# A change to a kernel

A Trainium2 kernel in Tile for eight cores. Each change is traced through the code before it is run; then its result is given, and at the end why.

## The inputs

From the reference program:

~~~python
kernel_name = 'mk_seq_preln_d1_jaxref_r8_404764'
~~~

The reference program's inputs, by name, type and shape, before any split over the cores:

~~~text
L0_attn_hidden_states: bfloat16 [2, 2048, 128]
L0_attn_rel_pos: bfloat16 [1]
L0_attn_Wq: bfloat16 [128, 128]
L0_attn_Wk: bfloat16 [128, 128]
L0_attn_Wv: bfloat16 [128, 128]
L0_attn_Wo: bfloat16 [128, 128]
L0_ffn_Wg: bfloat16 [128, 8]
L0_ffn_W1: bfloat16 [8, 128, 256]
L0_ffn_W2: bfloat16 [8, 256, 128]
~~~

## The kernel

This version passes the check below.

~~~python
import numpy as np
import ml_dtypes
import concourse.bass as bass
from concourse import mybir
from concourse.masks import make_identity
N_HEADS = 8
SEG = 512
NT = 4
EPS = 1e-5
A = mybir.AluOpType
F = mybir.ActivationFunctionType
AX = mybir.AxisListType
BF = mybir.dt.bfloat16
FP = mybir.dt.float32
def input_shard_spec():
    return {"L0_attn_hidden_states": ("core_a", ("core_b", "hbm"), None)}
def _tables():
    gamma = 1.0 - np.exp2(-5.0 - np.arange(N_HEADS, dtype=np.float64))
    i = np.arange(64)
    diff = i[None, :] - i[:, None]
    amask = np.zeros((2, 64, 4, 64))
    for g in range(4):
        for par in range(2):
            amask[par, :, g, :] = np.where(diff >= 0, 0.25 * gamma[2 * g + par] ** np.maximum(diff, 0), 0.0)
    gh = np.repeat(gamma, 16)
    t = np.arange(SEG)
    kdec = gh[None, None, :] ** (-(128 * np.arange(NT)[None, :, None] + np.arange(128)[:, None, None] + 1.0))
    qdec = 0.25 * gh[:, None] ** (t[None, :] + 1.0)
    par_row = (np.arange(128) // 16) % 2
    smask = (par_row[:, None] == (np.arange(32) // 16)[None, :]).astype(np.float64)
    kt_ = np.concatenate([kdec.reshape(128, -1), smask], axis=1)
    qt_ = np.concatenate([qdec, amask.reshape(128, -1)], axis=1)
    coef = np.zeros((8, 128, 8, 128))
    for p in range(8):
        for r in range(8):
            if r // 4 == p // 4 and r < p:
                coef[p, np.arange(128), r, np.arange(128)] = gh ** (SEG * (p - r))
    return [a.astype(ml_dtypes.bfloat16) for a in (kt_, qt_, coef.reshape(8, 128, 1024))]
def kernel(tc, ins, outs):
    nc = tc.nc
    E = mybir.EngineType
    with tc.sbuf_pool(name="sb", bufs=1) as sb, tc.psum_pool(name="ps", bufs=2) as ps, tc.manual_schedule(
            engines={E.PE, E.DVE, E.Activation, E.Pool, E.SP}):
        allst = sb.tile([128, 8, 32], BF, name="allst")
        ev = [sb.tile([128, 8, 256], BF, name=f"ev{h}") for h in range(2)]
        with tc.collective(replica_groups=[list(range(8))], shared_outs=[allst[:], ev[0][:], ev[1][:]], sems=3) as cc:
            _body(tc, nc, ins, outs[0], sb, ps, cc, allst, ev)
def _body(tc, nc, ins, out, sb, ps, cc, allst, ev):
    x = ins["L0_attn_hidden_states"]
    kt_np, qt_np, ct_np = _tables()
    ktab = nc.inline_tensor(kt_np)
    qtab = nc.inline_tensor(qt_np)
    ctab = nc.inline_tensor(ct_np)
    V, S, G, T = nc.vector, nc.scalar, nc.gpsimd, nc.tensor
    if True:
        def bank(tag, dt=FP):
            return ps.tile([128, 512], dt, name="bank" + tag, tag=tag, bufs=4 if tag == "A" else 2)
        xb = sb.tile([128, NT, 128], BF, name="xb")
        nc.sync.dma_start(out=xb[:], in_=x[0].rearrange("(n p) d -> p n d", p=128))
        wr = sb.tile([128, 3, 128], BF, name="wr")
        nc.sync.dma_start(out=wr[:, 0, :], in_=ins["L0_attn_Wk"][:, :])
        nc.sync.dma_start(out=wr[:, 1, :], in_=ins["L0_attn_Wv"][:, :])
        kta = sb.tile([128, 544], BF, name="kta")
        nc.sync.dma_start(out=kta[:], in_=ktab[:, :])
        kdec = kta[:, 0:512]
        smask = kta[:, 512:544]
        nc.sync.dma_start(out=wr[:, 2, :], in_=ins["L0_attn_Wq"][:, :])
        wo = sb.tile([128, 128], BF, name="wo")
        nc.sync.dma_start(out=wo[:], in_=ins["L0_attn_Wo"][:, :])
        wg = sb.tile([128, 8], BF, name="wg")
        nc.sync.dma_start(out=wg[:], in_=ins["L0_ffn_Wg"][:, :])
        qta = sb.tile([128, 768], BF, name="qta")
        nc.sync.dma_start(out=qta[:], in_=qtab[:, :])
        qdec = qta[:, 0:512]
        amask = qta[:, 512:768].rearrange("p (g c) -> p g c", g=4)
        w1 = sb.tile([128, 8, 128, 2], BF, name="w1")
        w2 = sb.tile([128, 8, 2, 128], BF, name="w2")
        nc.sync.dma_start(out=w1[:].rearrange("p e q k -> p e (q k)"), in_=ins["L0_ffn_W1"].rearrange("e d h -> d e h"))
        w2f = w2[:].rearrange("p e k d -> p e (k d)")
        w2d = ins["L0_ffn_W2"].rearrange("e (p k) d -> p e (k d)", k=2)
        for z in range(2):
            nc.sync.dma_start(out=w2f[:, 4 * z:4 * z + 4, :], in_=w2d[:, 4 * z:4 * z + 4, :])
        pid = nc.sync.partition_id()
        diag = sb.tile([128, 8, 128], BF, name="diag")
        nc.sync.dma_start(out=diag[:].rearrange("p r m -> p (r m)"),
                          in_=ctab[bass.ds(pid, 1), :, :].rearrange("o p r -> p (o r)"))
        xp = sb.tile([128, 2, 256], BF, name="xp")
        nc.sync.dma_start(out=xp[:], in_=x[0].rearrange("(h p k) d -> p h (k d)", h=2, k=2))
        S.preload_act_table_set("natural_log_exp_and_others")
        idb = sb.tile([128, 128], BF, name="idb")
        make_identity(nc, idb[:])
        ones = sb.tile([128, 1], BF, name="ones")
        G.memset(ones[:], 1.0 / 128)
        epsc = sb.tile([128, 1], FP, name="epsc")
        G.memset(epsc[:], EPS)
        vd = sb.tile([128, 8, 128], BF, name="vd")
        zt = sb.tile([128, 512], BF, name="zt")
        V.memset(zt[:], 0.0)
        V.memset(vd[:], 0.0)
        cmat = sb.tile([128, 128], BF, name="cmat")
        V.tensor_scalar(cmat[:], idb[:], -1.0 / 128, None, op0=A.add)
        wke = sb.tile([128, 2, 128], BF, name="wke")
        G.memset(wke[:], 0.0)
        def warm(n, cols=512):
            wbk = bank("B")
            for _ in range(n):
                T.matmul(wbk[:, 0:cols], zt[:, 0:128], zt[:, 0:cols], start=True, stop=True)
        warm(6)
        st = sb.tile([128, NT, 6], FP, name="st")
        mv = sb.tile([128, NT, 2], FP, name="mv")
        lnv = sb.tile([128, NT], FP, name="lnv")
        rs1 = sb.tile([128, NT], FP, name="rs1")
        xn = sb.tile([128, NT, 128], BF, name="xn")
        xt = sb.tile([128, 512], BF, name="xt")
        xr = sb.tile([128, 512], BF, name="xr")
        for par in range(2):
            G.tensor_copy(wke[:, par, :].rearrange("p (g r e) -> p g r e", g=4, r=2)[:, :, par, :],
                          wr[:, 0, :].rearrange("p (g r e) -> p g r e", g=4, r=2)[:, :, par, :])
        xrp = bank("B", BF)
        for n in range(NT):
            T.transpose(xrp[:, n * 128:(n + 1) * 128], xb[:, n, :], idb[:])
        warm(1)
        for h in range(2):
            hs = slice(2 * h, 2 * h + 2)
            for n in (2 * h, 2 * h + 1):
                V.bn_stats(st[:, n, :], xb[:, n, :])
            for n in (2 * h, 2 * h + 1):
                V.bn_aggr(mv[:, n, :], st[:, n, :])
            S.activation(lnv[:, hs], mv[:, hs, 1], F.Ln, bias=epsc[:])
            S.activation(rs1[:, hs], lnv[:, hs], F.Exp, scale=-0.5)
        S.copy(xr[:], xrp[:, 0:512])
        kd = sb.tile([128, NT, 128], BF, name="kd")
        vn = sb.tile([128, NT, 128], BF, name="vn")
        gw = bank("A")
        gwt = bank("A", BF)
        xtp = [bank("A", BF), bank("A", BF)]
        for h in range(2):
            for k in range(2):
                n = 2 * h + k
                V.tensor_scalar(xn[:, n, :], xb[:, n, :], mv[:, n, 0:1], rs1[:, n:n + 1], op0=A.subtract, op1=A.mult)
        kb = [bank("C"), bank("B")]
        vb = [bank("C"), bank("B")]
        def xnt(h):
            for k in range(2):
                T.transpose(xtp[h][:, k * 128:(k + 1) * 128], xn[:, 2 * h + k, :], idb[:])
            S.copy(xt[:, 256 * h:256 * h + 256], xtp[h][:, 0:256])
        def kv(h):
            for k in range(2):
                ns = slice(h * 256 + k * 128, h * 256 + k * 128 + 128)
                T.matmul(kb[h][:, k * 128:k * 128 + 128], xt[:, ns], wr[:, 0, :], start=True, stop=True)
            for k in range(2):
                ns = slice(h * 256 + k * 128, h * 256 + k * 128 + 128)
                T.matmul(vb[h][:, k * 128:k * 128 + 128], xt[:, ns], wr[:, 1, :], start=True, stop=True)
            hs = slice(2 * h, 2 * h + 2)
            V.tensor_tensor(kd[:, hs, :].rearrange("p n d -> p (n d)"), kb[h][:, 0:256], kdec[:, 256 * h:256 * h + 256], op=A.mult)
            S.copy(vn[:, hs, :].rearrange("p n d -> p (n d)"), vb[h][:, 0:256])
        wgx = sb.tile([128, 16], BF, name="wgx")
        wgo = sb.tile([128, 16], BF, name="wgo")
        wot = sb.tile([128, 128], BF, name="wot")
        wsum = sb.tile([128, 1], FP, name="wsum")
        wob = sb.tile([128, 1], BF, name="wob")
        T.matmul(gw[:, 0:8], cmat[:], wg[:], start=True, stop=True)
        T.transpose(gwt[:, 0:128], wo[:], idb[:])
        V.tensor_reduce(wsum[:], wo[:], axis=AX.X, op=A.add)
        V.tensor_scalar(wob[:], wsum[:], -1.0 / 128, None, op0=A.mult)
        xnt(0)
        xnt(1)
        kv(0)
        kv(1)
        S.copy(wgx[:, 0:8], gw[:, 0:8])
        kt2 = sb.tile([128, 8, 2, 64], BF, name="kt2")
        ktb = []
        for par in range(2):
            ktb.append(bank("A"))
            T.matmul(ktb[par][:], wke[:, par, :], xt[:], start=True, stop=True)
        qtb = bank("A")
        T.matmul(qtb[:], wr[:, 2, :], xt[:], start=True, stop=True)
        q = sb.tile([128, 512], BF, name="q")
        S.copy(kt2[:, :, 0, :], ktb[0][:].rearrange("p (c j) -> p c j", c=8))
        V.tensor_copy(kt2[:, :, 1, :], ktb[1][:].rearrange("p (c j) -> p c j", c=8))
        S.copy(q[:], qtb[:])
        S.copy(wot[:], gwt[:, 0:128])
        V.tensor_tensor(wgx[:, 8:16], gw[:, 0:8], wgx[:, 0:8], op=A.subtract)
        for cp in range(2):
            rows = slice(64, 128)
            src = slice(64 * cp, 64 * cp + 64)
            G.tensor_copy(vd[rows].rearrange("p (n c) (g r e) -> p n c g r e", c=2, g=4, r=2)[:, :, cp, :, 1, :],
                          vn[src].rearrange("p n (g r e) -> p n g r e", g=4, r=2)[:, :, :, 1, :])
        qd = sb.tile([128, 512], BF, name="qd")
        G.tensor_tensor(qd[:], q[:], qdec, op=A.mult)
        cgs = [slice(32 * g, 32 * g + 32) for g in range(4)]
        s4 = bank("C")
        for n in range(NT):
            for g in range(4):
                T.matmul(s4[cgs[g], 0:32], kd[:, n, cgs[g]], vn[:, n, cgs[g]], start=(n == 0), stop=(n == NT - 1),
                         tile_position=(0, 32 * g))
        lst = sb.tile([128, 32], BF, name="lst")
        V.tensor_tensor(lst[:], s4[:, 0:32], smask, op=A.mult)
        inc0 = cc.remote_dma_broadcast_einops(allst[:], lst[:], remote_sem=cc.sems[0], repeat="R p f -> S p R f")
        cc.wait_inc(cc.sems[0], inc0, acquire=[allst[:]])
        tb = bank("C")
        for n in range(3):
            for g in range(4):
                T.matmul(tb[cgs[g], n * 32:n * 32 + 32], kd[:, n, cgs[g]], vn[:, n, cgs[g]], start=True, stop=True,
                         tile_position=(0, 32 * g))
        for n in range(NT):
            for g in range(4):
                T.matmul(tb[cgs[g], 96 + n * 32:128 + n * 32], kd[0:64, n, cgs[g]], vn[0:64, n, cgs[g]], start=True,
                         stop=True, tile_position=(0, 32 * g))
        ssb = sb.tile([128, 7, 32], BF, name="ssb")
        V.tensor_tensor(ssb[:], tb[:, 0:224].rearrange("p (m c) -> p m c", m=7),
                        smask.unsqueeze(1).to_broadcast([128, 7, 32]), op=A.mult)
        gw2 = bank("A")
        ab = [bank("A") for _ in range(4)]
        att = sb.tile([128, 4, 8, 64], BF, name="att")
        raw = sb.tile([128, 2, 8, 64], BF, name="raw")
        am = [amask[:, g, :].unsqueeze(1).to_broadcast([128, 8, 64]) for g in range(4)]
        for g in range(4):
            for c in range(8):
                T.matmul(ab[g][:, c * 64:c * 64 + 64], kt2[cgs[g], c, :, :].rearrange("p a j -> p (a j)"),
                         q[cgs[g], c * 64:c * 64 + 64], start=True, stop=True, tile_position=(32 * g, 0))
            if g == 1:
                T.matmul(gw2[:, 0:8], wot[:], wgx[:, 0:8], start=True, stop=False)
                T.matmul(gw2[:, 0:8], wot[:], wgx[:, 8:16], start=False, stop=True)
        for g in range(2):
            V.tensor_tensor(att[:, g], ab[g][:].rearrange("p (c i) -> p c i", c=8), am[g], op=A.mult)
        for cp in range(2):
            rows = slice(0, 64)
            src = slice(64 * cp, 64 * cp + 64)
            S.copy(vd[rows].rearrange("p (n c) (g r e) -> p n c g r e", c=2, g=4, r=2)[:, :, cp, :, 0, :],
                   vn[src].rearrange("p n (g r e) -> p n g r e", g=4, r=2)[:, :, :, 0, :])
        for g in range(2):
            S.copy(raw[:, g].rearrange("p c i -> p (c i)"), ab[2 + g][:])
        S.copy(wgo[:, 0:8], gw2[:, 0:8])
        for g in range(2, 4):
            V.tensor_tensor(att[:, g], raw[:, g - 2], am[g], op=A.mult)
        V.tensor_tensor(wgo[:, 8:16], gw2[:, 0:8], wgo[:, 0:8], op=A.subtract)
        gb = bank("C")
        x2p = [bank("A"), bank("A")]
        for n in range(NT):
            h, k = n // 2, n % 2
            T.matmul(gb[:, n * 16:n * 16 + 16], xr[:, h * 256 + k:h * 256 + 256:2], wgx[:], start=(n == 0), stop=False)
        for h in range(2):
            T.matmul(x2p[h][:, 0:256], cmat[:], xr[:, 256 * h:256 * h + 256], start=True, stop=False)
        warm(2)
        ob = [bank("B"), bank("B")]
        def av(g):
            for c in range(8):
                T.matmul(ob[c // 4][cgs[g], (c % 4) * 64:(c % 4) * 64 + 64], vd[:, c, cgs[g]], att[:, g, c, :],
                         start=(c % 4 == 0), stop=False, tile_position=(0, 32 * g))
        def inter(gs, w, lo, hi, last=False):
            h = lo // 256
            for g in gs:
                T.matmul(ob[h][cgs[g], lo - 256 * h:hi - 256 * h], w[cgs[g], :], qd[cgs[g], lo:hi], start=False, stop=last,
                         tile_position=(32 * g, 32 * g))
        def inter_states(gs):
            inter(gs, ssb[:, 0, :], 128, 256)
            for n in range(2):
                inter(gs, ssb[:, n, :], 256, 512)
            inter(gs, ssb[:, 2, :], 384, 512)
            for n in range(NT):
                inter(gs, ssb[:, 3 + n, :], n * 128 + 64, n * 128 + 128)
        av(0)
        av(1)
        inter_states((0, 1))
        av(2)
        sip = bank("A")
        for r in range(8):
            T.matmul(sip[:, 0:32], diag[:, r, :], allst[:, r, :], start=(r == 0), stop=(r == 7))
        sin = sb.tile([128, 32], BF, name="sin")
        V.tensor_copy(sin[:], sip[:, 0:32])
        av(3)
        inter_states((2, 3))
        for h in range(2):
            inter(range(4), sin[:], 256 * h, 256 * h + 256, last=True)
        o = sb.tile([128, 512], BF, name="o")
        S.copy(o[:, 0:256], ob[0][:, 0:256])
        V.tensor_copy(o[:, 256:512], ob[1][:, 0:256])
        x2b = sb.tile([128, 2, 256], BF, name="x2b")
        x2q = sb.tile([128, 2, 256], BF, name="x2q")
        for h in range(2):
            hs = slice(256 * h, 256 * h + 256)
            T.matmul(x2p[h][:, 0:256], wo[:], o[:, hs], start=False, stop=False)
            T.matmul(x2p[h][:, 0:256], wob[:, 0:1].to_broadcast([128, 128]), o[:, hs], start=False, stop=True)
            S.copy(x2b[:, h, :], x2p[h][:, 0:256])
        for n in range(NT):
            h, k = n // 2, n % 2
            T.matmul(gb[:, n * 16:n * 16 + 16], o[:, h * 256 + k:h * 256 + 256:2], wgo[:], start=False, stop=(n == NT - 1))
        ops = bank("C")
        yb3 = [bank("B"), bank("B"), bank("C")]
        cw = sb.tile([128, 2, 8, 2], FP, name="cw")
        t4 = [128, NT]
        t48 = [128, NT, 8]
        def tl(shape, name):
            return sb.tile(shape, FP, name=name)
        l2, g2, r22, den, rd = [tl(t4, "g" + str(i)) for i in range(5)]
        lg, zc, zs, mx, ex, sel, selw, selu, ew, exu = [tl(t48, "h" + str(i)) for i in range(10)]
        def bc(a):
            return a.unsqueeze(2).to_broadcast(t48)
        def gate():
            V.tensor_reduce(lg[:], gb[:, 0:64].rearrange("p (n l e) -> p n e l", n=NT, l=2), axis=AX.X, op=A.add)
            V.tensor_tensor(x2q[:, 0, :], x2b[:, 0, :], x2b[:, 0, :], op=A.mult)
            V.max(mx[:, 0, :], lg[:, 0, :])
            V.max(mx[:, 1, :], lg[:, 1, :])
            V.tensor_tensor(x2q[:, 1, :], x2b[:, 1, :], x2b[:, 1, :], op=A.mult)
            V.max(mx[:, 2, :], lg[:, 2, :])
            V.max(mx[:, 3, :], lg[:, 3, :])
            V.tensor_tensor(zc[:], lg[:], bc(mx[:, :, 0]), op=A.subtract)
            V.tensor_tensor(sel[:], lg[:], bc(mx[:, :, 1]), op=A.is_ge)
            V.tensor_scalar(selw[:], sel[:], 1e-8, None, op0=A.add)
            yield
            for n in range(NT):
                h, k = n // 2, n % 2
                T.matmul(gb[:, 64 + n:65 + n], x2q[:, h, k:256:2], ones[:], start=True, stop=True)
            S.activation(l2[:], gb[:, 64:68], F.Ln, bias=epsc[:])
            S.activation(g2[:], l2[:], F.Exp, scale=-0.5)
            S.activation(r22[:], l2[:], F.Exp, scale=-1.0)
            yield
            V.tensor_tensor(zs[:], zc[:], bc(g2[:]), op=A.mult)
            V.tensor_tensor(selu[:], sel[:], bc(r22[:]), op=A.mult)
            S.activation(ex[:], zs[:], F.Exp)
            yield
            V.tensor_tensor(ew[:], ex[:], selw[:], op=A.mult)
            V.tensor_tensor(exu[:], ex[:], selu[:], op=A.mult)
            V.tensor_reduce(den[:], ew[:], axis=AX.X, op=A.add)
            V.reciprocal(rd[:], den[:])
            V.tensor_tensor(cw[:].rearrange("p h e k -> p h k e"),
                            exu[:].rearrange("p (h k) e -> p h k e", h=2),
                            rd[:].rearrange("p (h k) -> p h k", h=2).unsqueeze(3).to_broadcast([128, 2, 2, 8]), op=A.mult)
            yield
        steps = [(h, e) for h in range(2) for e in range(8)]
        rsq = {}
        ybs = {}
        ycs = {}
        def s_w1(s):
            h, e = steps[s]
            hb = bank("A")
            for k in range(2):
                T.matmul(hb[:, k * 256:k * 256 + 256], w1[:, e, :, k], x2b[:, h, :], start=True, stop=True)
            r = sb.tile([128, 512], BF, name="r", tag="r", bufs=8)
            S.activation(r[:], hb[:], F.Relu)
            rsq[s] = r
        def s_sq(s):
            r2 = sb.tile([128, 512], BF, name="r2", tag="r2", bufs=8)
            eng = G if s in POOL_SQ else V
            eng.tensor_tensor(r2[:], rsq[s][:], rsq[s][:], op=A.mult)
            rsq[s] = r2
        def s_w2(s):
            h, e = steps[s]
            if e % 2 == 0:
                ybs[s // 2] = yb3[s // 2 % 3]
            yb = ybs[s // 2]
            for k in range(2):
                c0 = ((e % 2) * 2 + k) * 128
                for hh in range(2):
                    T.matmul(yb[:, c0:c0 + 128], rsq[s][:, hh * 256 + k:hh * 256 + 256:2], w2[:, e, hh, :],
                             start=(hh == 0), stop=(hh == 1))
        def s_yc(s):
            h, e = steps[s]
            yb = ybs[s // 2]
            if e % 2 == 1:
                yc = sb.tile([128, 4, 128], BF, name="yc", tag="yc", bufs=2)
                V.tensor_tensor(yc[:], yb[:].rearrange("p (a d) -> p a d", a=4),
                                cw[:, h, e - 1:e + 1, :].rearrange("p e k -> p (e k)").unsqueeze(2).to_broadcast([128, 4, 128]), op=A.mult)
                ycs[s // 2] = yc
        def s_sum(p):
            h, ep = p // 4, p % 4
            for de in range(2):
                T.matmul(ops[:, h * 256:h * 256 + 256], idb[:], ycs[p][:, 2 * de:2 * de + 2, :].rearrange("p a d -> p (a d)"),
                         start=False, stop=(ep == 3 and de == 1))
        def s_attn(h):
            for k in range(2):
                n = 2 * h + k
                T.matmul(ops[:, h * 256 + k * 128:h * 256 + k * 128 + 128], o[:, h * 256 + k:h * 256 + 256:2], wo[:], start=(k == 0), stop=False)
        def s_fin(h):
            fin = sb.tile([128, 256], BF, name=f"fin{h}")
            V.tensor_tensor(fin[:], ops[:, h * 256:h * 256 + 256], xp[:, h, :], op=A.add)
            inc = cc.remote_dma_broadcast_einops(ev[h][:], fin[:], remote_sem=cc.sems[1 + h],
                                                 repeat="R p f -> S p R f")
            cc.wait_inc(cc.sems[1 + h], inc, acquire=[ev[h][:]])
            od = out.rearrange("b (s h p k) d -> h p (b s) (k d)", s=4, h=2, k=2)
            for z in range(2):
                nc.sync.dma_start(out=od[h, :, 4 * z:4 * z + 4, :], in_=ev[h][:, 4 * z:4 * z + 4, :])
        POOL_SQ = (2, 4, 6, 8, 10, 12, 14)
        gt = gate()
        for t in range(22):
            if t < 16:
                s_w1(t)
            if t == 0:
                next(gt)
                s_attn(0)
            if t == 1:
                next(gt)
            if 4 <= t and t % 2 == 1 and t - 4 < 16:
                s_yc(t - 4)
            if 0 <= t - 1 < 16:
                s_sq(t - 1)
            if t in (1, 2, 3):
                next(gt, None)
            if 0 <= t - 3 < 16:
                s_w2(t - 3)
            if t >= 7 and t % 2 == 1:
                p = (t - 7) // 2
                if p == 4:
                    s_attn(1)
                s_sum(p)
                if p % 4 == 3:
                    s_fin(p // 4)
~~~

## The check

Each version is built for the chip and then run in the instruction-level simulator with its race detector on. The run must end, and the outputs must be finite and agree with the reference within bounds. A version can fail by a data race, a semaphore race, a deadlock, NaN or inf, wrong values, a read of memory that it has not written, or a refusal by the build. The simulator fills memory that was never written with NaN and refuses most reads of bytes that still belong to an earlier tile. Tile gives a tile its slot at its first write; tiles of one tag take their slots in the order in which the code first writes them, while other ready work may be reordered; a deadlock over slots is found when the kernel is built. The race detector takes semaphore waits and drains, with what follows from them, as order. Queue order serves between TensorE's matmuls and transposes, except in the row-tile case below; on another engine it does not order a compute instruction's write after an earlier compute instruction's read, whatever the distance. It also counts as data races, when nothing orders them, two engines on one PSUM bank and 32-partition quadrant, reads included; two matmuls from different row tiles of one tiling mode into one bank and quadrant; and two Pool instructions in which different Q7 cores both read or both write the same 16 partitions, the cores being counted from each operand's start partition. A wait on an engine's compute instruction covers its earlier compute instructions. Most reads of SBUF or PSUM bytes last written under another tensor's name are refused, padding included.

## Change 1, to the kernel above

~~~diff
--- before.py
+++ after.py
@@ -56,7 +56,9 @@
         def bank(tag, dt=FP):
             return ps.tile([128, 512], dt, name="bank" + tag, tag=tag, bufs=4 if tag == "A" else 2)
         xb = sb.tile([128, NT, 128], BF, name="xb")
-        nc.sync.dma_start(out=xb[:], in_=x[0].rearrange("(n p) d -> p n d", p=128))
+        xd = x[0].rearrange("(n p) d -> p n d", p=128)
+        nc.sync.dma_start(out=xb[:, 0:2, :], in_=xd[:, 0:2, :])
+        nc.scalar.dma_start(out=xb[:, 2:4, :], in_=xd[:, 2:4, :])
         wr = sb.tile([128, 3, 128], BF, name="wr")
         nc.sync.dma_start(out=wr[:, 0, :], in_=ins["L0_attn_Wk"][:, :])
         nc.sync.dma_start(out=wr[:, 1, :], in_=ins["L0_attn_Wv"][:, :])
@@ -89,6 +91,9 @@
         S.preload_act_table_set("natural_log_exp_and_others")
         idb = sb.tile([128, 128], BF, name="idb")
         make_identity(nc, idb[:])
+        idr = sb.tile([128, 2], BF, name="idr")
+        with nc.allow_low_precision(reason="sums of zeros and one 1"):
+            V.tensor_reduce(idr[:], idb[:].rearrange("p (g z) -> p z g", g=4)[:, 0:2, :], axis=AX.X, op=A.add)
         ones = sb.tile([128, 1], BF, name="ones")
         G.memset(ones[:], 1.0 / 128)
         epsc = sb.tile([128, 1], FP, name="epsc")
@@ -163,11 +168,13 @@
         T.transpose(gwt[:, 0:128], wo[:], idb[:])
         V.tensor_reduce(wsum[:], wo[:], axis=AX.X, op=A.add)
         V.tensor_scalar(wob[:], wsum[:], -1.0 / 128, None, op0=A.mult)
+        S.copy(wgx[:, 0:8], gw[:, 0:8])
+        V.tensor_tensor(wgx[:, 8:16], gw[:, 0:8], wgx[:, 0:8], op=A.subtract)
+        S.copy(wot[:], gwt[:, 0:128])
         xnt(0)
         xnt(1)
         kv(0)
         kv(1)
-        S.copy(wgx[:, 0:8], gw[:, 0:8])
         kt2 = sb.tile([128, 8, 2, 64], BF, name="kt2")
         ktb = []
         for par in range(2):
@@ -179,8 +186,6 @@
         S.copy(kt2[:, :, 0, :], ktb[0][:].rearrange("p (c j) -> p c j", c=8))
         V.tensor_copy(kt2[:, :, 1, :], ktb[1][:].rearrange("p (c j) -> p c j", c=8))
         S.copy(q[:], qtb[:])
-        S.copy(wot[:], gwt[:, 0:128])
-        V.tensor_tensor(wgx[:, 8:16], gw[:, 0:8], wgx[:, 0:8], op=A.subtract)
         for cp in range(2):
             rows = slice(64, 128)
             src = slice(64 * cp, 64 * cp + 64)
@@ -211,6 +216,8 @@
         V.tensor_tensor(ssb[:], tb[:, 0:224].rearrange("p (m c) -> p m c", m=7),
                         smask.unsqueeze(1).to_broadcast([128, 7, 32]), op=A.mult)
         gw2 = bank("A")
+        T.matmul(gw2[:, 0:8], wot[:], wgx[:, 0:8], start=True, stop=False)
+        T.matmul(gw2[:, 0:8], wot[:], wgx[:, 8:16], start=False, stop=True)
         ab = [bank("A") for _ in range(4)]
         att = sb.tile([128, 4, 8, 64], BF, name="att")
         raw = sb.tile([128, 2, 8, 64], BF, name="raw")
@@ -219,11 +226,10 @@
             for c in range(8):
                 T.matmul(ab[g][:, c * 64:c * 64 + 64], kt2[cgs[g], c, :, :].rearrange("p a j -> p (a j)"),
                          q[cgs[g], c * 64:c * 64 + 64], start=True, stop=True, tile_position=(32 * g, 0))
-            if g == 1:
-                T.matmul(gw2[:, 0:8], wot[:], wgx[:, 0:8], start=True, stop=False)
-                T.matmul(gw2[:, 0:8], wot[:], wgx[:, 8:16], start=False, stop=True)
+        S.copy(wgo[:, 0:8], gw2[:, 0:8])
         for g in range(2):
             V.tensor_tensor(att[:, g], ab[g][:].rearrange("p (c i) -> p c i", c=8), am[g], op=A.mult)
+        V.tensor_tensor(wgo[:, 8:16], gw2[:, 0:8], wgo[:, 0:8], op=A.subtract)
         for cp in range(2):
             rows = slice(0, 64)
             src = slice(64 * cp, 64 * cp + 64)
@@ -231,18 +237,8 @@
                    vn[src].rearrange("p n (g r e) -> p n g r e", g=4, r=2)[:, :, :, 0, :])
         for g in range(2):
             S.copy(raw[:, g].rearrange("p c i -> p (c i)"), ab[2 + g][:])
-        S.copy(wgo[:, 0:8], gw2[:, 0:8])
         for g in range(2, 4):
             V.tensor_tensor(att[:, g], raw[:, g - 2], am[g], op=A.mult)
-        V.tensor_tensor(wgo[:, 8:16], gw2[:, 0:8], wgo[:, 0:8], op=A.subtract)
-        gb = bank("C")
-        x2p = [bank("A"), bank("A")]
-        for n in range(NT):
-            h, k = n // 2, n % 2
-            T.matmul(gb[:, n * 16:n * 16 + 16], xr[:, h * 256 + k:h * 256 + 256:2], wgx[:], start=(n == 0), stop=False)
-        for h in range(2):
-            T.matmul(x2p[h][:, 0:256], cmat[:], xr[:, 256 * h:256 * h + 256], start=True, stop=False)
-        warm(2)
         ob = [bank("B"), bank("B")]
         def av(g):
             for c in range(8):
@@ -263,6 +259,13 @@
         av(0)
         av(1)
         inter_states((0, 1))
+        gb = bank("C")
+        x2p = [bank("A"), bank("A")]
+        for n in range(NT):
+            h, k = n // 2, n % 2
+            T.matmul(gb[:, n * 16:n * 16 + 16], xr[:, h * 256 + k:h * 256 + 256:2], wgx[:], start=(n == 0), stop=False)
+        for h in range(2):
+            T.matmul(x2p[h][:, 0:256], cmat[:], xr[:, 256 * h:256 * h + 256], start=True, stop=False)
         av(2)
         sip = bank("A")
         for r in range(8):
@@ -297,6 +300,13 @@
         lg, zc, zs, mx, ex, sel, selw, selu, ew, exu = [tl(t48, "h" + str(i)) for i in range(10)]
         def bc(a):
             return a.unsqueeze(2).to_broadcast(t48)
+        scx = sb.tile([128, 2, 4, 32], BF, name="scx")
+        G.memset(scx[:], 0.0)
+        one2 = sb.tile([128, 2, 128], BF, name="one2")
+        G.tensor_copy(one2[:].rearrange("p j m -> p (j m)"), idr[:, 0:2].unsqueeze(2).to_broadcast([128, 2, 128]))
+        hx, sh = [sb.tile([128, 2, 8], FP, name="hx" + str(i)) for i in range(2)]
+        lnd, rsd, srd = [sb.tile([128, 2], FP, name="rd" + str(i)) for i in range(3)]
+        sct = sb.tile([128, 256], BF, name="sct")
         def gate():
             V.tensor_reduce(lg[:], gb[:, 0:64].rearrange("p (n l e) -> p n e l", n=NT, l=2), axis=AX.X, op=A.add)
             V.tensor_tensor(x2q[:, 0, :], x2b[:, 0, :], x2b[:, 0, :], op=A.mult)
@@ -318,25 +328,47 @@
             yield
             V.tensor_tensor(zs[:], zc[:], bc(g2[:]), op=A.mult)
             V.tensor_tensor(selu[:], sel[:], bc(r22[:]), op=A.mult)
+            yield
             S.activation(ex[:], zs[:], F.Exp)
+            S.activation(hx[:], zs[:, 2:4, :], F.Exp, scale=0.5)
             yield
             V.tensor_tensor(ew[:], ex[:], selw[:], op=A.mult)
             V.tensor_tensor(exu[:], ex[:], selu[:], op=A.mult)
             V.tensor_reduce(den[:], ew[:], axis=AX.X, op=A.add)
+            V.tensor_tensor(sh[:], hx[:], sel[:, 2:4, :], op=A.mult)
             V.reciprocal(rd[:], den[:])
             V.tensor_tensor(cw[:].rearrange("p h e k -> p h k e"),
                             exu[:].rearrange("p (h k) e -> p h k e", h=2),
                             rd[:].rearrange("p (h k) -> p h k", h=2).unsqueeze(3).to_broadcast([128, 2, 2, 8]), op=A.mult)
             yield
-        steps = [(h, e) for h in range(2) for e in range(8)]
+            S.activation(lnd[:], den[:, 2:4], F.Ln)
+            S.activation(rsd[:], lnd[:], F.Exp, scale=-0.5)
+            yield
+            V.tensor_tensor(srd[:], rsd[:], g2[:, 2:4], op=A.mult)
+            V.tensor_tensor(scx[:, :, :, 0:2], sh[:].rearrange("p k (g j) -> p k g j", j=2),
+                            srd[:].unsqueeze(2).unsqueeze(3).to_broadcast([128, 2, 4, 2]), op=A.mult)
+            yield
+            b = bank("A")
+            for k in range(2):
+                T.matmul(b[:, k:256:2], scx[:, k].rearrange("p g z -> p (g z)"), idb[:], start=True, stop=True)
+            S.copy(sct[:], b[:, 0:256])
+            yield
         rsq = {}
         ybs = {}
         ycs = {}
+        x2c = sb.tile([128, 8, 256], BF, name="x2c")
+        def s_x2c(g):
+            b = bank("A")
+            for j in range(2):
+                T.matmul(b[:, j * 256:j * 256 + 256], one2[cgs[g], j, :], sct[cgs[g], :], start=True, stop=True,
+                         tile_position=(32 * g, 0))
+            V.tensor_tensor(x2c[:, 2 * g:2 * g + 2, :], b[:].rearrange("p (j t) -> p j t", j=2),
+                            x2b[:, 1, :].unsqueeze(1).to_broadcast([128, 2, 256]), op=A.mult)
         def s_w1(s):
-            h, e = steps[s]
+            h, e = s // 8, s % 8
             hb = bank("A")
             for k in range(2):
-                T.matmul(hb[:, k * 256:k * 256 + 256], w1[:, e, :, k], x2b[:, h, :], start=True, stop=True)
+                T.matmul(hb[:, k * 256:k * 256 + 256], w1[:, e, :, k], x2c[:, e, :] if h else x2b[:, 0, :], start=True, stop=True)
             r = sb.tile([128, 512], BF, name="r", tag="r", bufs=8)
             S.activation(r[:], hb[:], F.Relu)
             rsq[s] = r
@@ -346,32 +378,29 @@
             eng.tensor_tensor(r2[:], rsq[s][:], rsq[s][:], op=A.mult)
             rsq[s] = r2
         def s_w2(s):
-            h, e = steps[s]
-            if e % 2 == 0:
-                ybs[s // 2] = yb3[s // 2 % 3]
-            yb = ybs[s // 2]
-            for k in range(2):
-                c0 = ((e % 2) * 2 + k) * 128
+            h, e = s // 8, s % 8
+            for k in range(2):
+                if h == 0:
+                    c0 = ((e % 2) * 2 + k) * 128
+                    dst = yb3[s // 2 % 3][:, c0:c0 + 128]
+                else:
+                    dst = ops[:, 256 + k * 128:384 + k * 128]
                 for hh in range(2):
-                    T.matmul(yb[:, c0:c0 + 128], rsq[s][:, hh * 256 + k:hh * 256 + 256:2], w2[:, e, hh, :],
-                             start=(hh == 0), stop=(hh == 1))
-        def s_yc(s):
-            h, e = steps[s]
-            yb = ybs[s // 2]
-            if e % 2 == 1:
-                yc = sb.tile([128, 4, 128], BF, name="yc", tag="yc", bufs=2)
-                V.tensor_tensor(yc[:], yb[:].rearrange("p (a d) -> p a d", a=4),
-                                cw[:, h, e - 1:e + 1, :].rearrange("p e k -> p (e k)").unsqueeze(2).to_broadcast([128, 4, 128]), op=A.mult)
-                ycs[s // 2] = yc
+                    T.matmul(dst, rsq[s][:, hh * 256 + k:hh * 256 + 256:2], w2[:, e, hh, :],
+                             start=(h == 0 and hh == 0), stop=(hh == 1 and (h == 0 or (e == 7 and k == 1))))
+        def s_yc(p):
+            yc = sb.tile([128, 4, 128], BF, name="yc", tag="yc", bufs=2)
+            V.tensor_tensor(yc[:], yb3[p % 3][:].rearrange("p (a d) -> p a d", a=4),
+                            cw[:, 0, 2 * p:2 * p + 2, :].rearrange("p e k -> p (e k)").unsqueeze(2).to_broadcast([128, 4, 128]), op=A.mult)
+            ycs[p] = yc
         def s_sum(p):
-            h, ep = p // 4, p % 4
             for de in range(2):
-                T.matmul(ops[:, h * 256:h * 256 + 256], idb[:], ycs[p][:, 2 * de:2 * de + 2, :].rearrange("p a d -> p (a d)"),
-                         start=False, stop=(ep == 3 and de == 1))
+                T.matmul(ops[:, 0:256], idb[:], ycs[p][:, 2 * de:2 * de + 2, :].rearrange("p a d -> p (a d)"),
+                         start=False, stop=(p == 3 and de == 1))
         def s_attn(h):
             for k in range(2):
-                n = 2 * h + k
-                T.matmul(ops[:, h * 256 + k * 128:h * 256 + k * 128 + 128], o[:, h * 256 + k:h * 256 + 256:2], wo[:], start=(k == 0), stop=False)
+                T.matmul(ops[:, h * 256 + k * 128:h * 256 + k * 128 + 128], o[:, h * 256 + k:h * 256 + 256:2], wo[:],
+                         start=(k == 0), stop=False)
         def s_fin(h):
             fin = sb.tile([128, 256], BF, name=f"fin{h}")
             V.tensor_tensor(fin[:], ops[:, h * 256:h * 256 + 256], xp[:, h, :], op=A.add)
@@ -381,9 +410,11 @@
             od = out.rearrange("b (s h p k) d -> h p (b s) (k d)", s=4, h=2, k=2)
             for z in range(2):
                 nc.sync.dma_start(out=od[h, :, 4 * z:4 * z + 4, :], in_=ev[h][:, 4 * z:4 * z + 4, :])
-        POOL_SQ = (2, 4, 6, 8, 10, 12, 14)
+        POOL_SQ = (3, 5, 7, 9, 11, 13)
         gt = gate()
-        for t in range(22):
+        for t in range(20):
+            if 8 <= t < 16 and t % 2 == 0:
+                s_x2c((t - 8) // 2)
             if t < 16:
                 s_w1(t)
             if t == 0:
@@ -391,18 +422,26 @@
                 s_attn(0)
             if t == 1:
                 next(gt)
-            if 4 <= t and t % 2 == 1 and t - 4 < 16:
-                s_yc(t - 4)
+            if t in (5, 7, 9, 11):
+                s_yc((t - 5) // 2)
             if 0 <= t - 1 < 16:
                 s_sq(t - 1)
-            if t in (1, 2, 3):
-                next(gt, None)
+            if t == 1:
+                next(gt)
+            if t in (2, 3, 4, 5, 6):
+                next(gt)
             if 0 <= t - 3 < 16:
-                s_w2(t - 3)
-            if t >= 7 and t % 2 == 1:
-                p = (t - 7) // 2
-                if p == 4:
+                if t - 3 == 8:
+                    pass
+                if t == 12:
                     s_attn(1)
-                s_sum(p)
-                if p % 4 == 3:
-                    s_fin(p // 4)
+                    for u in (8, 9):
+                        s_w2(u)
+                elif t != 11:
+                    s_w2(t - 3)
+            if t in (7, 9, 11):
+                s_sum((t - 7) // 2)
+            if t == 11:
+                s_sum(3)
+                s_fin(0)
+        s_fin(1)
~~~

### Trace

1. The hunks in order.
 - `xb` is loaded by two DMAs (sync for n 0:2, scalar for n 2:4).
 - `idr` [128,2] BF is a VectorE reduce of `idb`.
 - The copies out of `gw` and `gwt` (`wgx`, `wot`) move ahead of `xnt`.
 - The `gw2` matmuls (tag A) move ahead of the `ab` matmuls; the `wgo` copies move up.
 - `gb` (tag C), `x2p` (tag A) and their matmuls move behind `inter_states((0, 1))`; `warm(2)` (tag B) goes.
 - New: `scx`, `one2`, `hx`, `sh`, `lnd`, `rsd`, `srd`, `sct`, `x2c`; three more gate yields plus one tag A bank inside the gate.
 - Half 1 is pre-scaled by `s_x2c`, and `s_w2` for h=1 accumulates straight into `ops[:, 256:512]`.
 - `s_yc` and `s_sum` serve half 0 only; `POOL_SQ` and the main loop change.

2. `xb`: the two DMAs write disjoint n. `bn_stats`, the transposes and `xn` read slices of one tile, and Tile makes each reader wait for its writer. Both queues are HWDGE, there is no cast, and `xd` keeps the same axes.

3. `idr`: `rearrange("p (g z) -> p z g", g=4)[:, 0:2, :]` is [128,2,4], so idr[p,z] is the sum over g of idb[p,32g+z], which is 1 where p%32==z. The output is BF, and `allow_low_precision` encloses it. `idb` is written by `make_identity` before it. The sums are exact.

4. Tag A, four slots, in first-write order: gw, gwt, xtp0, xtp1, ktb0, ktb1, qtb, gw2, ab0 to ab3, x2p0, x2p1, sip, hb0. gw is released by the VectorE subtract and gwt by `S.copy(wot)`; neither needs anything later than the two TensorE instructions, so ktb0 and ktb1 get slots. qtb and gw2 follow xtp0 and xtp1, which `xnt` evacuates.
 Can ab3 block for ever as the fifth after gw2, ab0, ab1, ab2? Its slot comes from gw2 (`S.copy(wgo)`, then the VectorE subtract) or ab0 (att 0). On VectorE, att 0 and att 1 need ab0 and ab1 only. On ScalarE, the wgo copy stands before the raw copies that need ab3. No edge leads back to ab3. x2p0 and x2p1 come behind av(0) and av(1), after att 0 and att 1 and the raw copies can release banks; sip finds a third.

5. Tag C, two slots: kb0, vb0, s4, tb, gb, ops, yb3[2]. gb follows s4 (read by `lst`), ops follows tb (read by `ssb`), and yb3[2] follows gb, whose last reads are the `l2` activation at t=1; yb3[2] is first written at t=7. Tag B: with `warm(2)` gone, ob0 and ob1 follow kb1 and vb1, both evacuated inside `kv(1)`. No cycle there.

6. Is `wgx` or `wot` ready before its moved uses? The `gw2` matmuls read both after the early copies. `wgo` is read after the loop over h, far behind its writes. The `gb` group starts at n=0 with start and continues with `wgo`; its bank receives nothing else until `gb[:, 64:68]`, written after `lg` is read.

7. Gate trips. Yields: 1 selw, 2 r22, 3 selu, 4 hx, 5 cw, 6 rsd, 7 scx, 8 sct. Calls: t=0 gives 1; t=1 gives 2 and then 3; t=2 to 6 give 4 to 8. `cw` exists at t=3, before `s_yc(0)` at t=5. `sct` exists at t=6, before `s_x2c(0)` at t=8. No StopIteration occurs.

8. The algebra of half 1. sh·srd = exp(zs/2)·sel·den^-0.5·g2, whose square is ex·sel·r22/den, which is `cw`. It is non-negative, so relu(s·v)² = s²·relu(v)². den is at least 1, because the top expert has ex=1, so Ln is finite.
 Token order: `b[:, k:256:2]` receives scx[:,k]ᵀ, so column 2p+k holds row p of n=2+k, matching `x2b[:, 1, :]` and the stride-2 reads elsewhere. Row 32g+j is expert 2g+j. `one2[cgs[g], j, :]` picks that row for all 128 outputs. Expert e therefore reads `x2c[:, e, :]`, written at t=8+2g before s_w1(8+2g).

9. Unwritten bytes: `scx` is zeroed whole by `G.memset` before z 0:2 is filled; `b[:, 0:256]` is written by both k; in `s_x2c` both j fill 512 columns. The second start there clears bits only, and no later matmul adds. Shapes [128,2,4,2] for the scx product agree, with one PSUM input at most in `x2c`.

10. Is the `one2` copy legal? Its output is viewed as [128,256], its input as [128,2,128] with step 0 inside. The counts are both 256 and the order is the same, so the values are idr[p,j]. The skill pages do not say that both views must have one shape; a check of that kind would be the builder's own. Pool touches SBUF only, and both operands of this copy start at partition 0, so in it each core keeps its own partitions.

11. Row tiles: `s_x2c(g)` uses tile (32g,0). Its two matmuls share one row tile. A later g that gets the same bank does so after VectorE has read it, so a semaphore orders the two.

12. The half 0 banks: yb3[0] is written by s_w2(0),(1) at t=3,4, read at t=5, rewritten at t=9,10, read at t=11. yc slots: yc(2) at t=9 follows s_sum(0) at t=7; yc(3) at t=11 follows s_sum(1) at t=9. At t=11 `s_sum(2)`, then `s_sum(3)`, then `s_fin(0)`.

13. Does the start in `s_attn(1)` destroy half 0? The Trainium skill's PSUM page says a first matmul clears the bits of the whole 2 KiB bank, not the data. At t=12 half 0 is complete and nothing adds to it any more; the read in `s_fin(0)` is ordered against the write by bank tracking. k=1 finds clear bits and overwrites. s_w2(8) and (9) come behind it at t=12 because t=11 skips; s_w2(10) to (15) run at t=13 to 18 with start False, so they add. `s_fin(1)` follows the loop.

14. r and r2, eight slots each: r2(15) needs r2(7), freed by s_w2(7) at t=10. The late s_w2(8) delays no slot. VectorE's x2c at t=8 waits on TensorE, which waits on Relu releases by ScalarE; no VectorE instruction behind it is needed. `steps` has no remaining reader.

15. Precision: the scale and `x2c` are rounded to BF, and the square doubles their relative error to about a percent at most per token, averaging out over the sums; the rest of the path is BF already.

16. Weighing: the schedules, banks and values close. The riskiest access is `s_attn(1)` clearing the shared `ops` bank, closed by `if t == 12` behind `s_fin(0)` at t=11. What remains open is the builder's view of the two differing shapes in the `one2` copy. The forecast is a pass.

Verdict before the run: it passes the check (chance of passing: 73 in 100).

### Result

The version passed the check.

## Why change 1 passed

A near version read memory that it had not written, or went out of bounds:

~~~text
concourse.bass_interp.WorkerFailure: Worker process crashed during simulation: 1 (exit code 1), 2 (exit code 1), 3 (exit code 1), 4 (exit code 1), 5 (exit code 1), 6 (exit code 1), 7 (exit code 1), 8 (exit code 1)
Worker 1 raised RuntimeError: Attempt to read data for sbuf tensor wgo_208 (id: 37) accessed memory that's uninitialized
(The other workers' errors are in this exception's `raised`, and on stderr.)
~~~

From that version to this one:

~~~diff
--- before.py
+++ after.py
@@ -227,8 +227,8 @@
                 T.matmul(ab[g][:, c * 64:c * 64 + 64], kt2[cgs[g], c, :, :].rearrange("p a j -> p (a j)"),
                          q[cgs[g], c * 64:c * 64 + 64], start=True, stop=True, tile_position=(32 * g, 0))
-        V.tensor_tensor(wgo[:, 8:16], gw2[:, 0:8], wgo[:, 0:8], op=A.subtract)
+        S.copy(wgo[:, 0:8], gw2[:, 0:8])
         for g in range(2):
             V.tensor_tensor(att[:, g], ab[g][:].rearrange("p (c i) -> p c i", c=8), am[g], op=A.mult)
-        S.copy(wgo[:, 0:8], gw2[:, 0:8])
+        V.tensor_tensor(wgo[:, 8:16], gw2[:, 0:8], wgo[:, 0:8], op=A.subtract)
         for cp in range(2):
             rows = slice(0, 64)
~~~

The pass depends on every moved read still following its writer in program order, because Tile makes a read depend on a write only if that write is already recorded. The tightest place is the pair that splits `gw2` into `wgo`. Here `S.copy(wgo[:, 0:8], gw2[:, 0:8])` stands ahead of the loop over `att`, and `V.tensor_tensor(wgo[:, 8:16], gw2[:, 0:8], wgo[:, 0:8], op=A.subtract)` stands behind it, so the subtract waits for the copy.

The near version had the two lines the other way round. Its subtract read `wgo[:, 0:8]` before any instruction had written those bytes, and the message names just that tensor: `wgo_208` "accessed memory that's uninitialized". That rule comes from the check's text and the message.

The same order holds for `wgx`: `S.copy(wgx[:, 0:8], gw[:, 0:8])` precedes its subtract. In the second half, `s_x2c` first reads `sct` at t=8, and `S.copy(sct[:], b[:, 0:256])` is issued at t=6; `scx` is zeroed whole by `G.memset(scx[:], 0.0)` before `idb` is multiplied with it. `s_attn(1)` clears the written bits of the `ops` bank at t=12, after the last half 0 sum at t=11.

On a chip. No chip run of this version is shown, and a pass in the simulator leaves that open.

The trace in hindsight. The forecast was right. Step 4 touched the deciding pair, as `S.copy(wgo)`, then the VectorE subtract, but for slot release; step 6 closed the reads of `wgo` only with "far behind its writes" and did not state that the subtract itself reads `wgo[:, 0:8]`.

Step 1 is false in "three more gate yields": the gate had four yields and the diff adds four, which makes the eight that step 7 lists. Step 5 holds: the tag C order is kb0, vb0, s4, tb, gb, ops, yb3[2], `ops` is first written at t=0 and follows tb, and s_w2(4) first writes yb3[2] at t=7.

The pass settles the doubt of step 10 about the two shapes in the `one2` copy, and shows that the rounding weighed in step 15 stays within the check's bounds; it does not measure the estimate of a percent.

To carry over. When a change moves the copy and the subtract that split a value into two low-precision parts, check that the copy into the tile still precedes, in the code's order, the subtract that reads it.
